# A change to a kernel

A Trainium2 kernel in raw Bass for eight cores. Each change is traced through the code before it is run; then its result is given, and at the end why.

## The inputs

From the reference program:

~~~python
kernel_name = 'mk_xattn_seq_d1_seqx_r8_f6de38'
~~~

The reference program's inputs, by name, type and shape, before any split over the cores:

~~~text
x: float32 [32, 56, 512]
ctx_4096: float32 [32, 1500, 512]
mask_BxS2_ik0: int32 [32, 1500]
L0_xattn_Wq: float32 [512, 512]
L0_xattn_bq: float32 [512]
L0_xattn_Wk: float32 [512, 512]
L0_xattn_bk: float32 [512]
L0_xattn_Wv: float32 [512, 512]
L0_xattn_bv: float32 [512]
L0_xattn_Wo: float32 [512, 512]
L0_xattn_bo: float32 [512]
L0_xattn_ln_g: float32 [512]
L0_xattn_ln_b: float32 [512]
~~~

## The kernel

This version passes the check below. Parts that the changes do not touch are left out, as marked.

~~~python
from contextlib import ExitStack
import concourse.bass as bass
from concourse import mybir
F32 = mybir.dt.float32
F32R = mybir.dt.float32r
I32 = mybir.dt.int32
ALU = mybir.AluOpType
ACT = mybir.ActivationFunctionType
AX = mybir.AxisListType
P = 128
B_ALL, L, S, D = 32, 56, 1500, 512
CORES = 8
B = B_ALL // CORES
NH, HD = 32, 16
KT = D // P
NG = 4
T = B * NG
SC = 125
NCH = S // SC
NP = 6
SP_ = S // NP
NQ = 3
SQ = S // NQ
NV = 3
NR = 3
DH = D // 2
NJ = 4
PW = 2 * L
HW = NJ * PW
NX = B * L
NT = 2
TR = NX // NT
SH = 4
NSH = NCH // SH
NPR = 6
KR = 96
EPS = 1e-5
MASKED = -3.0e38
FLOOR = -1.0e38
N_CONST = P + 4 + 3 * KT
def build_program(nc, ctxT, maskT, xT, x_rows, wqT, wkT, wvT, woT, constants, bo, ln_g, ln_b, out):
    with ExitStack() as ctx:
        def sb(name, shape, dt=F32):
            return ctx.enter_context(nc.sbuf_tensor(name + "_sb", shape, dt))
        def psum(name, shape):
            return ctx.enter_context(nc.psum_tensor(name, shape, F32))
        def sem(name):
            return ctx.enter_context(nc.semaphore(name))
        kk = sb("kk", [P, NJ, S], F32R)
        k_hi = sb("k_hi", [P, S], F32R)
        k_lo = sb("k_lo", [P, S], F32R)
        p_ring = sb("p_ring", [P, NPR, NCH, PW])
        v_sb = sb("v_sb", [P, NCH, D])
        q_nat = sb("q_nat", [P, 2, NG, B, L], F32R)
        q32 = sb("q32", [P, NG, NJ, L])
        qt = sb("qt", [P, 2, NJ, 2, L], F32R)
        p_sum = sb("p_sum", [P, 2, NJ, PW])
        m_raw = sb("m_raw", [P, 2])
        m3 = sb("m3", [P, 2, 3], F32R)
        ident_r = sb("ident_r", [P, PW], F32R)
        o_rec = sb("o_rec", [P, PW])
        o_mul = sb("o_mul", [P, PW])
        o_even = sb("o_even", [P, L])
        att = sb("att", [P, NG, NX])
        ones = sb("ones", [P, 32])
        const_sb = sb("const", [P, N_CONST])
        ident = const_sb[:, 0:P]
        head_mask = const_sb[:, P:P + 2]
        even_mask, odd_mask = const_sb[:, P + 2:P + 3], const_sb[:, P + 3:P + 4]
        bq_sb, bk_sb, bv_sb = (const_sb[:, at:at + KT] for at in range(P + 4, N_CONST, KT))
        eps = sb("eps", [P, 1])
        first_root = sb("first_root", [P, 1])
        stats = sb("stats", [P, NT, 6])
# ... lines 74 to 83 left out
        with ExitStack() as pieces:
            raw = pieces.enter_context(nc.sbuf_tensor("raw_sb", [P, NR, KT, SP_], F32))
# ... lines 86 to 106 left out
        ps_rows = psum("ps_rows", [P, NQ, 512])
# ... lines 108 to 126 left out
        out_stored = sem("out_stored")
        consts_set = sem("consts_set")
        rows_set = sem("rows_set")
        ident_ready = sem("ident_ready")
        wk_hi_ready = sem("wk_hi_ready")
        wk_lo_ready = sem("wk_lo_ready")
        wv_hi_ready = sem("wv_hi_ready")
# ... lines 134 to 149 left out
        rows_done = sem("rows_done")
        raw_max_ready = sem("raw_max_ready")
        max_hi_ready = sem("max_hi_ready")
        max_ready = sem("max_ready")
        max_turned = sem("max_turned")
        max_row_ready = sem("max_row_ready")
        keys_done = sem("keys_done")
        exp_done = sem("exp_done")
        sum_ready = sem("sum_ready")
# ... lines 159 to 177 left out
        LAST = T - 1
        LO_V = (0, 1, 3, 5)
        def low_split(b, i):
            if b == 0:
                if i in LO_V:
                    return c_lo_ready_v, LO_V.index(i) + 1
                return c_lo_ready, (2, 4).index(i) + 1
            return c_lo_ready, 2 + (b - 1) * NP + i + 1
        def parts(t):
            if t == 0:
                return ("k", 0), ("k", 1), ("v", 0), ("k", 2), ("v", 1), ("v", 2)
            return ("k", 0), ("k", 1), ("k", 2), ("v", 0), ("v", 1), ("v", 2)
        def part_bank(t, kind, i):
            return (ps_k, ps_v)[parts(t).index((kind, i)) % 2]
        def bank_taken(t, kind, i):
            n = parts(t).index((kind, i))
            if n < 2 and t == 0:
                return None
            u, (was, j) = (t, parts(t)[n - 2]) if n >= 2 else (t - 1, parts(t - 1)[n + 4])
            return (k_lo_ready, u * NQ + j + 1) if was == "k" else (v_ready, u * NV + j + 1)
        def last_sum(j, i):
            return p_sum[0:SC, LAST % 2, j] if i == 0 else p_sum[0:SC, (LAST + 1) % 2, 2 * (j - 2) + i - 1]
        block = ctx.enter_context(nc.Block())
        @block.sync
        def _(sp):
            def load_piece(b, i):
                if b or i >= NR:
                    before, j = divmod(b * NP + i - NR, NP)
                    sp.wait_ge(c_hi_ready, before * NP + j + 1)
                    sp.wait_ge(*low_split(before, j))
                sp.dma_start(raw[:, i % NR], ctxT[b, i]).then_inc(raw_loaded[i % NR], 16)
            def load_queries(b):
                sp.wait_ge(qt_ready, b * NG)
                for j in range(NJ):
                    for s, half in enumerate((0, 0, 1)):
                        sp.dma_start(q32[32 * s:32 * s + 32, :, j],
                                     q_nat[32 * j:32 * j + 32, half, :, b].bitcast(F32)).then_inc(q32_loaded, 16)
            def load_keys(t, j):
                sp.wait_ge(k_lo_ready, (t + 1) * NQ)
                if t:
                    sp.wait_ge(keys_done, ((t - 1) * NJ + j + 1) * NSH)
                if t % NG == 0 and t:
                    mask_row(t // NG, j)
                rows = slice(32 * j, 32 * j + 32)
                sp.dma_start(kk[0:32, j].bitcast(F32), k_hi[rows].bitcast(F32)).then_inc(kk_loaded[j], 16)
                sp.dma_start(kk[32:64, j].bitcast(F32), k_lo[rows].bitcast(F32)).then_inc(kk_loaded[j], 16)
                sp.dma_start(kk[64:96, j].bitcast(F32), k_hi[rows].bitcast(F32)).then_inc(kk_loaded[j], 16)
            def mask_row(b, j):
                sp.dma_start(kk[KR:KR + 1, j].bitcast(F32),
                             kk[100 + b:101 + b, 0].bitcast(F32)).then_inc(mask_row_loaded[j], 16)
# ... lines 228 to 244 left out
            for j in range(NJ):
                sp.dma_start(kk[KR:KR + 1, j].bitcast(F32), mask_bias[0:1]).then_inc(mask_row_loaded[j], 16)
            sp.wait_ge(mask_loaded, 32)
            for j in range(NJ):
# ... lines 249 to 281 left out
        def _(pe):
            def project_q():
                pe.wait_ge(x_loaded, 16)
                pe.wait_ge(wq_loaded, 16)
                for g in range(NG):
                    for k in range(KT):
                        mm = nc.tensor.matmul(q_banks[g][:, 0:NX], wq_raw[:, k, g * P:(g + 1) * P],
                                              x_raw[:, k], start=(k == 0), stop=(k == KT - 1))
                    mm.then_inc(qproj_done, 1)
            def project_k(t, q, steps=range(KT)):
                b, g = divmod(t, NG)
                if steps[0] == 0:
                    if g == 0:
                        for i in (2 * q, 2 * q + 1):
                            pe.wait_ge(c_hi_ready, b * NP + i + 1)
                            pe.wait_ge(*low_split(b, i))
                    if q == 0 and t < 2:
                        pe.wait_ge(wk_lo_ready, t + 1)
                    if bank_taken(t, "k", q):
                        pe.wait_ge(*bank_taken(t, "k", q))
                bank = part_bank(t, "k", q)[:, 0:SQ]
                keys = slice(q * SQ, (q + 1) * SQ)
                for k in steps:
                    nc.tensor.matmul(bank, wk_hi[:, g, k], c_hi[:, k, keys], start=(k == 0), stop=False)
                    nc.tensor.matmul(bank, wk_hi[:, g, k], c_lo[:, k, keys], start=False, stop=False)
                    mm = nc.tensor.matmul(bank, wk_lo[:, g, k], c_hi[:, k, keys], start=False,
                                          stop=(k == KT - 1))
                if steps[-1] == KT - 1:
                    mm.then_inc(kproj_done, 1)
            def project_v(t, first, end):
                g = t % NG
                h = g // 2
                for step in range(first, end):
                    n, c, k = step // 8, step // 4 % 2, step % 4
                    if step % 8 == 0:
                        if t == 0 and n == 0:
                            pe.wait_ge(wv_lo_ready, 1)
                        if t == 2 and n == 0:
                            pe.wait_ge(wv_lo_last_ready, 1)
                        if bank_taken(t, "v", n):
                            pe.wait_ge(*bank_taken(t, "v", n))
                    at = ((g % 2) * 2 * NV + 2 * n + c) * SC
                    keys = slice(at, at + SC)
                    bank = part_bank(t, "v", n)[0:SC, c * DH:(c + 1) * DH]
                    hi, lo = c_hi[:, k, keys], c_lo[:, k, keys]
                    nc.tensor.matmul(bank, hi, wv_hi[:, h, k], start=(k == 0), stop=False)
                    nc.tensor.matmul(bank, hi, wv_lo[:, h, k], start=False, stop=False)
                    mm = nc.tensor.matmul(bank, lo, wv_hi[:, h, k], start=False, stop=(k == KT - 1))
                    if step % 8 == 7:
                        mm.then_inc(vproj_done, 1)
            def score_rows(u):
                t, j = divmod(u, NJ)
                pe.wait_ge(kk_loaded[j], 48 * (t + 1))
                pe.wait_ge(mask_row_loaded[j], 16 * (t // NG + 1))
                if j == 0:
                    pe.wait_ge(qt_ready, t + 1)
                if t == 0:
                    pe.wait_ge(q_raw_ready, NG)
                    pe.wait_ge(rows_set, 1)
                if u:
                    pe.wait_ge(max_row_ready, u)
                q = qt[0:KR + 1, t % 2, j].rearrange("p h l -> p (h l)")
                for c in range(NQ):
                    mm = nc.tensor.matmul(ps_rows[0:PW, c, 0:SQ], q, kk[0:KR + 1, j, c * SQ:(c + 1) * SQ],
                                          start=True, stop=True)
                mm.then_inc(rows_done, 1)
            def turn_max(u):
                pe.wait_ge(max_ready, u + 1)
                nc.tensor.matmul(ps_rows[0:3, 0, 0:PW], m3[0:PW, u % 2], ident_r[0:PW],
                                 start=True, stop=True).then_inc(max_turned, 1)
            def score_keys(u, i):
                t, j = divmod(u, NJ)
                n = u * NSH + i
                if i == 0:
                    pe.wait_ge(max_row_ready, u + 1)
                if n >= 2:
                    pe.wait_ge(exp_done, n - 1)
                q = qt[0:KR + 3, t % 2, j].rearrange("p h l -> p (h l)")
                for c in range(SH):
                    at = (i * SH + c) * SC
                    mm = nc.tensor.matmul(ps_keys[n % 2][0:SC, c * PW:(c + 1) * PW], kk[0:KR + 3, j, at:at + SC], q,
                                          start=True, stop=True)
                mm.then_inc(keys_done, 1)
            def times_v(t, i=None):
                g = t % NG
                if i is None:
                    pe.wait_ge(exp_done, (t + 1) * NJ * NSH)
                else:
                    pe.wait_ge(exp_done, ((t + 1) * NJ - 1) * NSH + i + 1)
                if i is None or i == 0:
                    if t:
                        pe.wait_ge(mul_ready, t)
                    if g % 2 == 0:
                        pe.wait_ge(v_ready, (t + 2) * NV)
                    elif t == LAST:
                        pe.wait_ge(v_ready, T * NV)
                for c in range(NCH) if i is None else range(i * SH, (i + 1) * SH):
                    for j in range(NJ):
                        at = g * P + 32 * j
                        nc.tensor.matmul(
                            ps_o[32 * j:32 * j + 32, 0:PW], v_sb[0:SC, c, at:at + 32],
                            p_ring[0:SC, (t * NJ + j) % NPR, c],
                            start=(c == 0), stop=(c == NCH - 1), skip_group_check=True)
            def denominators(t):
                if t == LAST:
                    pe.wait_ge(tail_sum_ready, 2)
                    for j in range(2):
                        nc.tensor.matmul(
                            ps_o[32 * j:32 * j + 32, PW:2 * PW], ones[0:SC, 0:32],
                            p_sum[0:SC, t % 2, j], start=True, stop=True, skip_group_check=True)
                    for j in range(2, NJ):
                        for i in range(NSH):
                            pe.wait_ge(sum_ready, t * NJ + (j - 2) * NSH + i + 1)
                            mm = nc.tensor.matmul(
                                ps_o[32 * j:32 * j + 32, PW:2 * PW], ones[0:SC, 0:32], last_sum(j, i),
                                start=(i == 0), stop=(i == NSH - 1), skip_group_check=True)
                else:
                    pe.wait_ge(sum_ready, (t + 1) * NJ)
                    for j in range(NJ):
                        mm = nc.tensor.matmul(
                            ps_o[32 * j:32 * j + 32, PW:2 * PW], ones[0:SC, 0:32],
                            p_sum[0:SC, t % 2, j], start=True, stop=True, skip_group_check=True)
                mm.then_inc(pv_done, 1)
            def out_product(i, g):
                if i == 0 and g == 0:
                    pe.wait_ge(wo_loaded, 32)
                    pe.wait_ge(v_ready, T * NV - 1)
                if i == 1 and g == 0:
                    pe.wait_ge(v_ready, T * NV)
                if i == 1:
                    pe.wait_ge(att_ready, T - NG + g + 1)
                mm = nc.tensor.matmul(out_banks[i][0:TR, :], att[:, g, i * TR:(i + 1) * TR],
                                      wo_out[:, g], start=(g == 0), stop=(g == NG - 1))
                if g == NG - 1:
                    mm.then_inc(out_done, 1)
            project_k(0, 0)
            project_k(0, 1)
            project_v(0, 0, 8)
            project_k(0, 2)
            project_v(0, 8, 16)
            project_q()
            project_v(0, 16, 24)
            pe.wait_ge(consts_set, 1)
            pe.wait_ge(ident_ready, 1)
            project_k(1, 0)
            score_rows(0)
            project_k(1, 1)
            turn_max(0)
            project_k(1, 2, range(0, 2))
            score_keys(0, 0)
            score_keys(0, 1)
            score_rows(1)
            project_k(1, 2, range(2, 4))
            project_v(1, 0, 3)
            score_keys(0, 2)
            turn_max(1)
            project_v(1, 3, 5)
            score_keys(1, 0)
            score_keys(1, 1)
            score_rows(2)
            project_v(1, 5, 10)
            score_keys(1, 2)
            turn_max(2)
            project_v(1, 10, 12)
            score_keys(2, 0)
            score_keys(2, 1)
            score_rows(3)
            project_v(1, 12, 17)
            score_keys(2, 2)
            turn_max(3)
            project_v(1, 17, 19)
            score_keys(3, 0)
            score_keys(3, 1)
            score_rows(4)
            project_v(1, 19, 24)
            score_keys(3, 2)
            for t in range(2, LAST):
                u = (t - 1) * NJ
                turn_max(u)
                project_k(t, 0, range(0, 2))
                score_keys(u, 0)
                score_keys(u, 1)
                score_rows(u + 1)
                project_k(t, 0, range(2, 4))
                project_k(t, 1)
                score_keys(u, 2)
                turn_max(u + 1)
                project_k(t, 2, range(0, 2))
                score_keys(u + 1, 0)
                score_keys(u + 1, 1)
                score_rows(u + 2)
                project_k(t, 2, range(2, 4))
                times_v(t - 2)
                denominators(t - 2)
                score_keys(u + 1, 2)
                turn_max(u + 2)
                project_v(t, 0, 2)
                score_keys(u + 2, 0)
                score_keys(u + 2, 1)
                score_rows(u + 3)
                project_v(t, 2, 12)
                score_keys(u + 2, 2)
                turn_max(u + 3)
                project_v(t, 12, 14)
                score_keys(u + 3, 0)
                score_keys(u + 3, 1)
                score_rows(u + 4)
                project_v(t, 14, 24)
                score_keys(u + 3, 2)
            u = (LAST - 1) * NJ
            turn_max(u)
            project_k(LAST, 0, range(0, 2))
            score_keys(u, 0)
            score_keys(u, 1)
            score_rows(u + 1)
            project_k(LAST, 0, range(2, 4))
            project_k(LAST, 1)
            score_keys(u, 2)
            turn_max(u + 1)
            project_k(LAST, 2, range(0, 2))
            score_keys(u + 1, 0)
            score_keys(u + 1, 1)
            score_rows(u + 2)
            project_k(LAST, 2, range(2, 4))
            times_v(LAST - 2)
            denominators(LAST - 2)
            score_keys(u + 1, 2)
            turn_max(u + 2)
            project_v(LAST, 0, 2)
            score_keys(u + 2, 0)
            score_keys(u + 2, 1)
            score_rows(u + 3)
            project_v(LAST, 2, 8)
            score_keys(u + 2, 2)
            turn_max(u + 3)
            project_v(LAST, 8, 10)
            score_keys(u + 3, 0)
            score_keys(u + 3, 1)
            score_rows(u + 4)
            project_v(LAST, 10, 16)
            score_keys(u + 3, 2)
            u = LAST * NJ
            turn_max(u)
            project_v(LAST, 16, 18)
            score_keys(u, 0)
            score_keys(u, 1)
            score_rows(u + 1)
            project_v(LAST, 18, 24)
            score_keys(u, 2)
            turn_max(u + 1)
            out_product(0, 0)
            score_keys(u + 1, 0)
            score_keys(u + 1, 1)
            score_rows(u + 2)
            times_v(LAST - 1)
            denominators(LAST - 1)
            score_keys(u + 1, 2)
            turn_max(u + 2)
            out_product(0, 1)
            score_keys(u + 2, 0)
            score_keys(u + 2, 1)
            score_rows(u + 3)
            out_product(0, 2)
            out_product(0, 3)
            out_product(1, 0)
            score_keys(u + 2, 2)
            turn_max(u + 3)
            out_product(1, 1)
            for i in range(NSH):
                score_keys(u + 3, i)
            for i in range(NSH):
                times_v(LAST, i)
            denominators(LAST)
            out_product(1, 2)
            out_product(1, 3)
        @block.scalar
        def _(act):
            def split_hi(b, i):
                act.wait_ge(raw_loaded[i % NR], (b * 2 + i // NR + 1) * 16)
                if b:
                    act.wait_ge(kproj_done, (b * NG - 1) * NQ + i // 2 + 1)
                    if i >= NV:
                        act.wait_ge(vproj_done, (b * NG - 1) * NV + i - NV + 1)
                nc.scalar.copy(c_hi[:, :, i * SP_:(i + 1) * SP_], raw[:, i % NR]).then_inc(c_hi_ready, 1)
            def evict_k_hi(t, q):
                g = t % NG
                act.wait_ge(kproj_done, t * NQ + q + 1)
                if t and q == 0:
                    for j in range(NJ):
                        act.wait_ge(kk_loaded[j], 48 * t)
                nc.scalar.activation(k_hi[:, q * SQ:(q + 1) * SQ], part_bank(t, "k", q)[:, 0:SQ], ACT.Identity,
                                     bias=bk_sb[:, g:g + 1]).then_inc(k_hi_ready, 1)
            def evict_v(t, n):
                g = t % NG
                act.wait_ge(vproj_done, t * NV + n + 1)
                if t >= NG and g % 2 == 0 and n == 0:
                    act.wait_ge(pv_done, t - 2)
                if t == 1 and n == 0:
                    act.wait_ge(mask_loaded, 32)
                    for j in range(NJ):
                        act.wait_ge(mask_row_loaded[j], 16)
                c = (g % 2) * 2 * NV + 2 * n
                half = slice((g // 2) * DH, (g // 2 + 1) * DH)
                nc.scalar.copy(v_sb[0:SC, c:c + 2, half], part_bank(t, "v", n)[0:SC, :].rearrange(
                    "p (c n) -> p c n", c=2)).then_inc(v_ready, 1)
            def evict_max(u):
                t, j = divmod(u, NJ)
                act.wait_ge(max_turned, u + 1)
                nc.scalar.copy(qt[KR:KR + 3, t % 2, j], ps_rows[0:3, 0, 0:PW].rearrange(
                    "p (h l) -> p h l", h=2)).then_inc(max_row_ready, 1)
            def exps(u, parts_of_unit):
                if u >= NPR:
                    act.wait_ge(pv_done, (u - NPR) // NJ + 1)
                for i in parts_of_unit:
                    n = u * NSH + i
                    act.wait_ge(keys_done, n + 1)
                    nc.scalar.activation(p_ring[0:SC, u % NPR, i * SH:(i + 1) * SH],
                                         ps_keys[n % 2][0:SC, 0:SH * PW].rearrange("p (c n) -> p c n", c=SH),
                                         ACT.Exp).then_inc(exp_done, 1)
            AB, C = (0, 1), (2,)
            def split_wk_hi(i):
                groups = (slice(0, 1), slice(1, NG))[i]
                act.wait_ge(wk_loaded[i], 16)
                nc.scalar.copy(wk_hi[:, groups], wk_raw[:, groups]).then_inc(wk_hi_ready, 1)
            def split_wv_hi(h):
                act.wait_ge(wv_loaded[h], 16)
                nc.scalar.copy(wv_hi[:, h], wv_raw[:, h]).then_inc(wv_hi_ready, 1)
            split_wk_hi(0)
            split_hi(0, 0)
# ... lines 611 to 613 left out
            split_hi(0, 3)
            act.wait_ge(consts_loaded, 16)
            evict_k_hi(0, 0)
            split_hi(0, 4)
# ... lines 618 to 623 left out
            for g in range(NG):
                act.wait_ge(q_raw_ready, g + 1)
                nc.scalar.copy(q_nat[:, 0, g], q_raw[:, g].rearrange("p (b l) -> p b l", b=B)).then_inc(q_hi_ready, 1)
            act.wait_ge(q_hi_ready, NG)
            for j in range(NJ):
                nc.scalar.copy(q32[0:32, :, j], q_nat[32 * j:32 * j + 32, 0, :, 0].bitcast(F32)).then_inc(q32_set_act, 1)
            for j in range(2):
                nc.scalar.copy(q32[32:64, :, j], q_nat[32 * j:32 * j + 32, 0, :, 0].bitcast(F32)).then_inc(q32_set_act, 1)
            evict_v(0, 2)
            split_wv_hi(1)
            act.wait_ge(wk_lo_ready, 2)
            act.wait_ge(wv_lo_last_ready, 1)
            evict_k_hi(1, 0)
            evict_max(0)
            evict_k_hi(1, 1)
            exps(0, AB)
            evict_k_hi(1, 2)
            evict_max(1)
            exps(0, C)
            exps(1, AB)
            evict_v(1, 0)
            evict_max(2)
            exps(1, C)
            exps(2, AB)
            evict_v(1, 1)
            evict_max(3)
            exps(2, C)
            exps(3, AB)
            evict_v(1, 2)
            for t in range(2, LAST):
                b, g = divmod(t, NG)
                u = (t - 1) * NJ
                ahead = g == NG - 1 and b < B - 1
                evict_max(u)
                exps(u - 1, C)
                if g == 0:
                    split_hi(b, 5)
                exps(u, AB)
                evict_k_hi(t, 0)
                if ahead:
                    split_hi(b + 1, 0)
                evict_k_hi(t, 1)
                evict_max(u + 1)
                exps(u, C)
                exps(u + 1, AB)
                if ahead:
                    split_hi(b + 1, 1)
                evict_k_hi(t, 2)
                if ahead:
                    split_hi(b + 1, 2)
                evict_max(u + 2)
                exps(u + 1, C)
                exps(u + 2, AB)
                evict_v(t, 0)
                if ahead:
                    split_hi(b + 1, 3)
                evict_max(u + 3)
                exps(u + 2, C)
                exps(u + 3, AB)
                evict_v(t, 1)
                if ahead:
                    split_hi(b + 1, 4)
                evict_v(t, 2)
            u = (LAST - 1) * NJ
            evict_max(u)
            exps(u - 1, C)
            exps(u, AB)
            evict_k_hi(LAST, 0)
            evict_k_hi(LAST, 1)
            evict_max(u + 1)
            exps(u, C)
            exps(u + 1, AB)
            evict_k_hi(LAST, 2)
            evict_max(u + 2)
            exps(u + 1, C)
            exps(u + 2, AB)
            evict_max(u + 3)
            exps(u + 2, C)
            evict_v(LAST, 0)
            exps(u + 3, AB)
            u = LAST * NJ
            evict_max(u)
            exps(u - 1, C)
            evict_v(LAST, 1)
            exps(u, AB)
            evict_max(u + 1)
            evict_v(LAST, 2)
            exps(u, C)
            exps(u + 1, AB)
            evict_max(u + 2)
            exps(u + 1, C)
            exps(u + 2, AB)
            evict_max(u + 3)
            exps(u + 2, C)
            exps(u + 3, AB)
            exps(u + 3, C)
            act.wait_ge(consts_set, 1)
            nc.scalar.activation(first_root[:, :], eps[:, :], ACT.Sqrt)
            def root(i):
                act.wait_ge(mv_ready, i + 1)
                nc.scalar.activation(std[0:TR, i:i + 1], mv[0:TR, i, 1:2], ACT.Sqrt,
                                     bias=eps[0:TR, :]).then_inc(std_ready, 1)
            root(0)
            act.wait_ge(nmean_ready, 1)
            act.wait_ge(rstd_ready, 1)
            nc.scalar.activation(y[0:TR, 0], y[0:TR, 0], ACT.Identity, bias=nmean[0:TR, :],
                                 scale=rstd[0:TR, 0:1]).then_inc(yn_ready, 1)
            root(1)
        @block.vector
        def _(dve):
            def split_lo(i):
                dve.wait_ge(c_hi_ready, i + 1)
                keys = slice(i * SP_, (i + 1) * SP_)
                nc.vector.tensor_tensor(c_lo[:, :, keys], raw[:, i % NR], c_hi[:, :, keys].bitcast(F32),
                                        ALU.subtract).then_inc(c_lo_ready_v, 1)
            def evict_k_lo(t, q):
                g = t % NG
                cols = slice(q * SQ, (q + 1) * SQ)
                dve.wait_ge(k_hi_ready, t * NQ + q + 1)
                nc.vector.scalar_tensor_tensor(
                    out=k_lo[:, cols], in0=part_bank(t, "k", q)[:, 0:SQ], scalar=bk_sb[:, g:g + 1],
                    in1=k_hi[:, cols].bitcast(F32), op0=ALU.add, op1=ALU.subtract).then_inc(k_lo_ready, 1)
            def row_max(u):
                m = m_raw[0:PW, u % 2:u % 2 + 1]
                hi = m3[0:PW, u % 2, 1:2]
                dve.wait_ge(rows_done, u + 1)
                nc.vector.tensor_reduce(m, ps_rows[0:PW, :, 0:SQ], AX.XY, ALU.max).then_inc(raw_max_ready, 1)
                dve.wait_ge(raw_max_ready, u + 1)
                nc.vector.tensor_scalar(hi, m, FLOOR, None, ALU.max).then_inc(max_hi_ready, 1)
                dve.wait_ge(max_hi_ready, u + 1)
                nc.vector.scalar_tensor_tensor(out=m3[0:PW, u % 2, 2:3], in0=m, scalar=FLOOR, in1=hi.bitcast(F32),
                                               op0=ALU.max, op1=ALU.subtract).then_inc(max_ready, 1)
            def chunk_sum(u):
                t, j = divmod(u, NJ)
                dve.wait_ge(exp_done, (u + 1) * NSH)
                if t >= 2 and j == 0:
                    dve.wait_ge(pv_done, t - 1)
                nc.vector.tensor_reduce(p_sum[0:SC, t % 2, j], p_ring[0:SC, u % NPR].rearrange("p c n -> p n c"),
                                        AX.X, ALU.add).then_inc(sum_ready, 1)
            def part_sum(j, i):
                u = LAST * NJ + j
                dve.wait_ge(exp_done, u * NSH + i + 1)
                if i == 1:
                    dve.wait_ge(pv_done, LAST)
                nc.vector.tensor_reduce(last_sum(j, i), p_ring[0:SC, u % NPR, i * SH:(i + 1) * SH].rearrange("p c n -> p n c"),
                                        AX.X, ALU.add).then_inc(sum_ready, 1)
            def normalise(t):
                b, g = divmod(t, NG)
                dve.wait_ge(pv_done, t + 1)
                nc.vector.reciprocal(o_rec[:, :], ps_o[:, PW:2 * PW]).then_inc(rec_ready, 1)
                dve.wait_ge(rec_ready, t + 1)
                nc.vector.tensor_tensor(o_mul[:, :], ps_o[:, 0:PW], o_rec[:, :], ALU.mult).then_inc(mul_ready, 1)
                dve.wait_ge(mul_ready, t + 1)
                nc.vector.tensor_scalar(o_even[:, :], o_mul[:, 0:L], even_mask, bv_sb[:, g:g + 1],
                                        ALU.mult, ALU.add).then_inc(even_ready, 1)
                dve.wait_ge(even_ready, t + 1)
                nc.vector.scalar_tensor_tensor(
                    out=att[:, g, b * L:(b + 1) * L], in0=o_mul[:, L:PW], scalar=odd_mask,
                    in1=o_even[:, :], op0=ALU.mult, op1=ALU.add).then_inc(att_ready, 1)
            def split_wk_lo(i):
                groups = (slice(0, 1), slice(1, NG))[i]
                dve.wait_ge(wk_hi_ready, i + 1)
                nc.vector.tensor_tensor(wk_lo[:, groups], wk_raw[:, groups], wk_hi[:, groups].bitcast(F32),
                                        ALU.subtract).then_inc(wk_lo_ready, 1)
            nc.vector.memset(ones[:, :], 1.0)
            nc.vector.memset(eps[:, :], EPS)
            nc.vector.memset(m3[:, :, :].bitcast(F32), 1.0).then_inc(consts_set, 1)
            split_wk_lo(0)
            split_lo(0)
            split_lo(1)
            dve.wait_ge(wv_hi_ready, 1)
            nc.vector.tensor_tensor(wv_lo[:, 0], wv_raw[:, 0], wv_hi[:, 0].bitcast(F32),
                                    ALU.subtract).then_inc(wv_lo_ready, 1)
            split_lo(3)
            dve.wait_ge(consts_loaded, 16)
            evict_k_lo(0, 0)
            nc.vector.tensor_copy(ident_r[:, :], ident[:, 0:PW]).then_inc(ident_ready, 1)
            split_lo(5)
            dve.wait_ge(mask_loaded, 16)
            nc.vector.tensor_scalar(mask_bias, mask_i, 0, MASKED, ALU.is_equal, ALU.mult).then_inc(mask_ready, 1)
            evict_k_lo(0, 1)
            evict_k_lo(0, 2)
            split_wk_lo(1)
            for g in range(NG):
                dve.wait_ge(qproj_done, g + 1)
                nc.vector.tensor_scalar(q_raw[:, g], q_banks[g][:, 0:NX], bq_sb[:, g:g + 1], HD ** -0.5,
                                        ALU.add, ALU.mult).then_inc(q_raw_ready, 1)
            for g in range(NG):
                dve.wait_ge(q_hi_ready, g + 1)
                nc.vector.tensor_tensor(q_nat[:, 1, g], q_raw[:, g].rearrange("p (b l) -> p b l", b=B),
                                        q_nat[:, 0, g].bitcast(F32), ALU.subtract).then_inc(q_lo_ready, 1)
            for j in range(2, NJ):
                nc.vector.tensor_copy(q32[32:64, :, j], q_nat[32 * j:32 * j + 32, 0, :, 0].bitcast(F32)).then_inc(
                    q32_set_dve, 1)
            dve.wait_ge(q_lo_ready, NG)
            for j in range(NJ):
                nc.vector.tensor_copy(q32[64:96, :, j], q_nat[32 * j:32 * j + 32, 1, :, 0].bitcast(F32)).then_inc(
                    q32_set_dve, 1)
            row_max(0)
            evict_k_lo(1, 0)
            evict_k_lo(1, 1)
            row_max(1)
            evict_k_lo(1, 2)
            chunk_sum(0)
            row_max(2)
            chunk_sum(1)
            row_max(3)
            chunk_sum(2)
            row_max(4)
            for t in range(2, T):
                u = (t - 1) * NJ
                chunk_sum(u - 1)
                row_max(u + 1)
                evict_k_lo(t, 0)
                evict_k_lo(t, 1)
                chunk_sum(u)
                row_max(u + 2)
                evict_k_lo(t, 2)
                chunk_sum(u + 1)
                row_max(u + 3)
                normalise(t - 2)
                chunk_sum(u + 2)
                row_max(u + 4)
            def tile_sum(i):
                dve.wait_ge(out_done, i + 1)
                dve.wait_ge(xb_ready, 1)
                nc.vector.tensor_tensor(y[0:TR, i], out_banks[i][0:TR, :], y[0:TR, i], ALU.add).then_inc(y_ready, 1)
                dve.wait_ge(y_ready, i + 1)
                nc.vector.bn_stats(stats[0:TR, i], y[0:TR, i]).then_inc(stats_ready, 1)
                dve.wait_ge(stats_ready, i + 1)
                nc.vector.bn_aggr(mv[0:TR, i], stats[0:TR, i]).then_inc(mv_ready, 1)
            def root_inverse(i):
                dve.wait_ge(std_ready, i + 1)
                nc.vector.reciprocal(rstd[0:TR, i:i + 1], std[0:TR, i:i + 1]).then_inc(rstd_ready, 1)
            u = LAST * NJ
            chunk_sum(u - 1)
            row_max(u + 1)
            row_max(u + 2)
            normalise(LAST - 1)
            tile_sum(0)
            row_max(u + 3)
            for j in range(2, NJ):
                for i in range(NSH):
                    part_sum(j, i)
            root_inverse(0)
            dve.wait_ge(rstd_ready, 1)
            nc.vector.scalar_tensor_tensor(
                out=nmean[0:TR, :], in0=mv[0:TR, 0, 0:1], scalar=-1.0, in1=rstd[0:TR, 0:1],
                op0=ALU.mult, op1=ALU.mult).then_inc(nmean_ready, 1)
# ... lines 873 to 886 left out
        def _(pool):
            def split_lo(b, i):
                pool.wait_ge(c_hi_ready, b * NP + i + 1)
                keys = slice(i * SP_, (i + 1) * SP_)
                nc.gpsimd.tensor_tensor(c_lo[:, :, keys], raw[:, i % NR], c_hi[:, :, keys].bitcast(F32),
                                        ALU.subtract).then_inc(c_lo_ready, 1)
            def query_blocks(t):
# ... lines 894 to 899 left out
                if t >= 2:
                    pool.wait_ge(keys_done, (t - 1) * NJ * NSH)
                nc.gpsimd.tensor_tensor(
                    qt[0:KR, t % 2], q32[0:KR, g].unsqueeze(2).to_broadcast([KR, NJ, 2, L]),
                    head_mask[0:KR].unsqueeze(1).unsqueeze(3).to_broadcast([KR, NJ, 2, L]),
                    ALU.mult).then_inc(qt_ready, 1)
            nc.gpsimd.memset(qt[KR:KR + 3, :, :, :, :].bitcast(F32), 1.0)
            nc.gpsimd.memset(kk[KR:KR + 3, :, :].bitcast(F32), -1.0).then_inc(rows_set, 1)
            pool.wait_ge(rows_set, 1)
            split_lo(0, 2)
# ... lines 910 to 928 left out
            for j in range(2):
                u = LAST * NJ + j
                part = p_ring[0:SC, u % NPR]
                pool.wait_ge(exp_done, (u + 1) * NSH)
                if j == 0:
                    pool.wait_ge(pv_done, LAST - 1)
# ... lines 935 to 949 left out
def kernel(x, ctx_4096, mask_BxS2_ik0, L0_xattn_Wq, L0_xattn_bq, L0_xattn_Wk, L0_xattn_bk,
# ... lines 951 to 954 left out
    def c(a):
        return np.ascontiguousarray(a)
    def weight(w):
        return c(np.asarray(w).T.reshape(KT, P, D).transpose(1, 0, 2).reshape(P, KT * D))
    def column(v):
        return c(np.asarray(v).reshape(KT, P).T)
# ... lines 961 to 982 left out
    ap = {n: nc.dram_tensor(n, a.shape, mybir.dt.from_np(a.dtype), kind="ExternalInput").ap()
          for n, a in in_maps[0].items()}
    out = nc.dram_tensor("out", (NX, D), F32, kind="ExternalOutput").ap()
# ... lines 986 to 990 left out
~~~

## The check

Each version is built for the chip and then run in the instruction-level simulator with its race detector on. The run must end, and the outputs must be finite and agree with the reference within bounds. A version can fail by a data race, a semaphore race, a deadlock, NaN or inf, wrong values, a read of memory that it has not written, or a refusal by the build. The simulator fills memory that was never written with NaN and refuses most reads of bytes that still belong to an earlier tile.

## Change 1, to the kernel above

~~~diff
--- before.py
+++ after.py
@@ -56,8 +56,7 @@
         qt = sb("qt", [P, 2, NJ, 2, L], F32R)
         p_sum = sb("p_sum", [P, 2, NJ, PW])
         m_raw = sb("m_raw", [P, 2])
-        m3 = sb("m3", [P, 2, 3], F32R)
-        ident_r = sb("ident_r", [P, PW], F32R)
+        m2 = sb("m2", [P, 2, 2], F32R)
         o_rec = sb("o_rec", [P, PW])
         o_mul = sb("o_mul", [P, PW])
         o_even = sb("o_even", [P, L])
@@ -127,7 +126,6 @@
         out_stored = sem("out_stored")
         consts_set = sem("consts_set")
         rows_set = sem("rows_set")
-        ident_ready = sem("ident_ready")
         wk_hi_ready = sem("wk_hi_ready")
         wk_lo_ready = sem("wk_lo_ready")
         wv_hi_ready = sem("wv_hi_ready")
@@ -151,7 +149,6 @@
         raw_max_ready = sem("raw_max_ready")
         max_hi_ready = sem("max_hi_ready")
         max_ready = sem("max_ready")
-        max_turned = sem("max_turned")
         max_row_ready = sem("max_row_ready")
         keys_done = sem("keys_done")
         exp_done = sem("exp_done")
@@ -339,21 +336,17 @@
                     pe.wait_ge(q_raw_ready, NG)
                     pe.wait_ge(rows_set, 1)
                 if u:
-                    pe.wait_ge(max_row_ready, u)
+                    pe.wait_ge(raw_max_ready, u)
                 q = qt[0:KR + 1, t % 2, j].rearrange("p h l -> p (h l)")
                 for c in range(NQ):
                     mm = nc.tensor.matmul(ps_rows[0:PW, c, 0:SQ], q, kk[0:KR + 1, j, c * SQ:(c + 1) * SQ],
                                           start=True, stop=True)
                 mm.then_inc(rows_done, 1)
-            def turn_max(u):
-                pe.wait_ge(max_ready, u + 1)
-                nc.tensor.matmul(ps_rows[0:3, 0, 0:PW], m3[0:PW, u % 2], ident_r[0:PW],
-                                 start=True, stop=True).then_inc(max_turned, 1)
             def score_keys(u, i):
                 t, j = divmod(u, NJ)
                 n = u * NSH + i
                 if i == 0:
-                    pe.wait_ge(max_row_ready, u + 1)
+                    pe.wait_ge(max_row_ready, 32 * (u + 1))
                 if n >= 2:
                     pe.wait_ge(exp_done, n - 1)
                 q = qt[0:KR + 3, t % 2, j].rearrange("p h l -> p (h l)")
@@ -422,130 +415,110 @@
             project_q()
             project_v(0, 16, 24)
             pe.wait_ge(consts_set, 1)
-            pe.wait_ge(ident_ready, 1)
             project_k(1, 0)
             score_rows(0)
             project_k(1, 1)
-            turn_max(0)
-            project_k(1, 2, range(0, 2))
+            score_rows(1)
+            project_k(1, 2)
             score_keys(0, 0)
             score_keys(0, 1)
-            score_rows(1)
-            project_k(1, 2, range(2, 4))
             project_v(1, 0, 3)
             score_keys(0, 2)
-            turn_max(1)
-            project_v(1, 3, 5)
+            score_rows(2)
+            project_v(1, 3, 7)
             score_keys(1, 0)
             score_keys(1, 1)
-            score_rows(2)
-            project_v(1, 5, 10)
+            project_v(1, 7, 10)
             score_keys(1, 2)
-            turn_max(2)
-            project_v(1, 10, 12)
+            score_rows(3)
+            project_v(1, 10, 14)
             score_keys(2, 0)
             score_keys(2, 1)
-            score_rows(3)
-            project_v(1, 12, 17)
+            project_v(1, 14, 17)
             score_keys(2, 2)
-            turn_max(3)
-            project_v(1, 17, 19)
+            score_rows(4)
+            project_v(1, 17, 21)
             score_keys(3, 0)
             score_keys(3, 1)
-            score_rows(4)
-            project_v(1, 19, 24)
+            project_v(1, 21, 24)
             score_keys(3, 2)
             for t in range(2, LAST):
                 u = (t - 1) * NJ
-                turn_max(u)
-                project_k(t, 0, range(0, 2))
+                score_rows(u + 1)
+                project_k(t, 0)
                 score_keys(u, 0)
                 score_keys(u, 1)
-                score_rows(u + 1)
-                project_k(t, 0, range(2, 4))
-                project_k(t, 1)
+                project_k(t, 1, range(0, 3))
                 score_keys(u, 2)
-                turn_max(u + 1)
-                project_k(t, 2, range(0, 2))
+                score_rows(u + 2)
+                project_k(t, 1, range(3, 4))
+                project_k(t, 2)
                 score_keys(u + 1, 0)
                 score_keys(u + 1, 1)
-                score_rows(u + 2)
-                project_k(t, 2, range(2, 4))
                 times_v(t - 2)
                 denominators(t - 2)
                 score_keys(u + 1, 2)
-                turn_max(u + 2)
-                project_v(t, 0, 2)
+                score_rows(u + 3)
+                project_v(t, 0, 7)
                 score_keys(u + 2, 0)
                 score_keys(u + 2, 1)
-                score_rows(u + 3)
-                project_v(t, 2, 12)
+                project_v(t, 7, 12)
                 score_keys(u + 2, 2)
-                turn_max(u + 3)
-                project_v(t, 12, 14)
+                score_rows(u + 4)
+                project_v(t, 12, 19)
                 score_keys(u + 3, 0)
                 score_keys(u + 3, 1)
-                score_rows(u + 4)
-                project_v(t, 14, 24)
+                project_v(t, 19, 24)
                 score_keys(u + 3, 2)
             u = (LAST - 1) * NJ
-            turn_max(u)
-            project_k(LAST, 0, range(0, 2))
+            score_rows(u + 1)
+            project_k(LAST, 0)
             score_keys(u, 0)
             score_keys(u, 1)
-            score_rows(u + 1)
-            project_k(LAST, 0, range(2, 4))
-            project_k(LAST, 1)
+            project_k(LAST, 1, range(0, 3))
             score_keys(u, 2)
-            turn_max(u + 1)
-            project_k(LAST, 2, range(0, 2))
+            score_rows(u + 2)
+            project_k(LAST, 1, range(3, 4))
+            project_k(LAST, 2)
             score_keys(u + 1, 0)
             score_keys(u + 1, 1)
-            score_rows(u + 2)
-            project_k(LAST, 2, range(2, 4))
             times_v(LAST - 2)
             denominators(LAST - 2)
             score_keys(u + 1, 2)
-            turn_max(u + 2)
-            project_v(LAST, 0, 2)
+            score_rows(u + 3)
+            project_v(LAST, 0, 5)
             score_keys(u + 2, 0)
             score_keys(u + 2, 1)
-            score_rows(u + 3)
-            project_v(LAST, 2, 8)
+            project_v(LAST, 5, 8)
             score_keys(u + 2, 2)
-            turn_max(u + 3)
-            project_v(LAST, 8, 10)
+            score_rows(u + 4)
+            project_v(LAST, 8, 13)
             score_keys(u + 3, 0)
             score_keys(u + 3, 1)
-            score_rows(u + 4)
-            project_v(LAST, 10, 16)
+            project_v(LAST, 13, 16)
             score_keys(u + 3, 2)
             u = LAST * NJ
-            turn_max(u)
-            project_v(LAST, 16, 18)
+            score_rows(u + 1)
+            project_v(LAST, 16, 21)
             score_keys(u, 0)
             score_keys(u, 1)
-            score_rows(u + 1)
-            project_v(LAST, 18, 24)
+            project_v(LAST, 21, 24)
             score_keys(u, 2)
-            turn_max(u + 1)
+            score_rows(u + 2)
             out_product(0, 0)
+            out_product(0, 1)
             score_keys(u + 1, 0)
             score_keys(u + 1, 1)
-            score_rows(u + 2)
             times_v(LAST - 1)
             denominators(LAST - 1)
             score_keys(u + 1, 2)
-            turn_max(u + 2)
-            out_product(0, 1)
-            score_keys(u + 2, 0)
-            score_keys(u + 2, 1)
             score_rows(u + 3)
             out_product(0, 2)
             out_product(0, 3)
+            score_keys(u + 2, 0)
+            score_keys(u + 2, 1)
             out_product(1, 0)
             score_keys(u + 2, 2)
-            turn_max(u + 3)
             out_product(1, 1)
             for i in range(NSH):
                 score_keys(u + 3, i)
@@ -584,11 +557,13 @@
                 half = slice((g // 2) * DH, (g // 2 + 1) * DH)
                 nc.scalar.copy(v_sb[0:SC, c:c + 2, half], part_bank(t, "v", n)[0:SC, :].rearrange(
                     "p (c n) -> p c n", c=2)).then_inc(v_ready, 1)
-            def evict_max(u):
+            def lay_max(u):
                 t, j = divmod(u, NJ)
-                act.wait_ge(max_turned, u + 1)
-                nc.scalar.copy(qt[KR:KR + 3, t % 2, j], ps_rows[0:3, 0, 0:PW].rearrange(
-                    "p (h l) -> p h l", h=2)).then_inc(max_row_ready, 1)
+                act.wait_ge(max_ready, u + 1)
+                for s in range(2):
+                    act.dma_start(
+                        qt[KR + 1 + s:KR + 2 + s, t % 2, j].bitcast(F32).rearrange("p h l -> p (h l)"),
+                        m2[0:PW, u % 2, s:s + 1].bitcast(F32)).then_inc(max_row_ready, 16)
             def exps(u, parts_of_unit):
                 if u >= NPR:
                     act.wait_ge(pv_done, (u - NPR) // NJ + 1)
@@ -634,89 +609,77 @@
             act.wait_ge(wk_lo_ready, 2)
             act.wait_ge(wv_lo_last_ready, 1)
             evict_k_hi(1, 0)
-            evict_max(0)
+            lay_max(0)
             evict_k_hi(1, 1)
-            exps(0, AB)
             evict_k_hi(1, 2)
-            evict_max(1)
-            exps(0, C)
-            exps(1, AB)
+            lay_max(1)
+            exps(0, range(NSH))
             evict_v(1, 0)
-            evict_max(2)
-            exps(1, C)
-            exps(2, AB)
+            lay_max(2)
+            exps(1, range(NSH))
+            lay_max(3)
             evict_v(1, 1)
-            evict_max(3)
-            exps(2, C)
-            exps(3, AB)
+            exps(2, range(NSH))
+            lay_max(4)
             evict_v(1, 2)
+            exps(3, range(NSH))
             for t in range(2, LAST):
                 b, g = divmod(t, NG)
                 u = (t - 1) * NJ
                 ahead = g == NG - 1 and b < B - 1
-                evict_max(u)
-                exps(u - 1, C)
                 if g == 0:
                     split_hi(b, 5)
+                lay_max(u + 1)
+                evict_k_hi(t, 0)
                 exps(u, AB)
-                evict_k_hi(t, 0)
                 if ahead:
                     split_hi(b + 1, 0)
+                exps(u, C)
                 evict_k_hi(t, 1)
-                evict_max(u + 1)
-                exps(u, C)
+                lay_max(u + 2)
+                evict_k_hi(t, 2)
                 exps(u + 1, AB)
                 if ahead:
                     split_hi(b + 1, 1)
-                evict_k_hi(t, 2)
-                if ahead:
                     split_hi(b + 1, 2)
-                evict_max(u + 2)
                 exps(u + 1, C)
+                lay_max(u + 3)
                 exps(u + 2, AB)
                 evict_v(t, 0)
                 if ahead:
                     split_hi(b + 1, 3)
-                evict_max(u + 3)
                 exps(u + 2, C)
+                lay_max(u + 4)
+                evict_v(t, 1)
                 exps(u + 3, AB)
-                evict_v(t, 1)
                 if ahead:
                     split_hi(b + 1, 4)
                 evict_v(t, 2)
+                exps(u + 3, C)
             u = (LAST - 1) * NJ
-            evict_max(u)
-            exps(u - 1, C)
+            lay_max(u + 1)
+            evict_k_hi(LAST, 0)
+            exps(u, range(NSH))
+            evict_k_hi(LAST, 1)
+            lay_max(u + 2)
+            evict_k_hi(LAST, 2)
+            exps(u + 1, range(NSH))
+            lay_max(u + 3)
+            exps(u + 2, range(NSH))
+            evict_v(LAST, 0)
+            lay_max(u + 4)
+            exps(u + 3, range(NSH))
+            u = LAST * NJ
+            evict_v(LAST, 1)
+            lay_max(u + 1)
             exps(u, AB)
-            evict_k_hi(LAST, 0)
-            evict_k_hi(LAST, 1)
-            evict_max(u + 1)
-            exps(u, C)
-            exps(u + 1, AB)
-            evict_k_hi(LAST, 2)
-            evict_max(u + 2)
-            exps(u + 1, C)
-            exps(u + 2, AB)
-            evict_max(u + 3)
-            exps(u + 2, C)
-            evict_v(LAST, 0)
-            exps(u + 3, AB)
-            u = LAST * NJ
-            evict_max(u)
-            exps(u - 1, C)
-            evict_v(LAST, 1)
-            exps(u, AB)
-            evict_max(u + 1)
             evict_v(LAST, 2)
             exps(u, C)
-            exps(u + 1, AB)
-            evict_max(u + 2)
-            exps(u + 1, C)
-            exps(u + 2, AB)
-            evict_max(u + 3)
-            exps(u + 2, C)
-            exps(u + 3, AB)
-            exps(u + 3, C)
+            lay_max(u + 2)
+            exps(u + 1, range(NSH))
+            lay_max(u + 3)
+            exps(u + 2, range(NSH))
+            exps(u + 3, range(NSH))
             act.wait_ge(consts_set, 1)
             nc.scalar.activation(first_root[:, :], eps[:, :], ACT.Sqrt)
             def root(i):
@@ -745,13 +708,13 @@
                     in1=k_hi[:, cols].bitcast(F32), op0=ALU.add, op1=ALU.subtract).then_inc(k_lo_ready, 1)
             def row_max(u):
                 m = m_raw[0:PW, u % 2:u % 2 + 1]
-                hi = m3[0:PW, u % 2, 1:2]
+                hi = m2[0:PW, u % 2, 0:1]
                 dve.wait_ge(rows_done, u + 1)
                 nc.vector.tensor_reduce(m, ps_rows[0:PW, :, 0:SQ], AX.XY, ALU.max).then_inc(raw_max_ready, 1)
                 dve.wait_ge(raw_max_ready, u + 1)
                 nc.vector.tensor_scalar(hi, m, FLOOR, None, ALU.max).then_inc(max_hi_ready, 1)
                 dve.wait_ge(max_hi_ready, u + 1)
-                nc.vector.scalar_tensor_tensor(out=m3[0:PW, u % 2, 2:3], in0=m, scalar=FLOOR, in1=hi.bitcast(F32),
+                nc.vector.scalar_tensor_tensor(out=m2[0:PW, u % 2, 1:2], in0=m, scalar=FLOOR, in1=hi.bitcast(F32),
                                                op0=ALU.max, op1=ALU.subtract).then_inc(max_ready, 1)
             def chunk_sum(u):
                 t, j = divmod(u, NJ)
@@ -786,8 +749,7 @@
                 nc.vector.tensor_tensor(wk_lo[:, groups], wk_raw[:, groups], wk_hi[:, groups].bitcast(F32),
                                         ALU.subtract).then_inc(wk_lo_ready, 1)
             nc.vector.memset(ones[:, :], 1.0)
-            nc.vector.memset(eps[:, :], EPS)
-            nc.vector.memset(m3[:, :, :].bitcast(F32), 1.0).then_inc(consts_set, 1)
+            nc.vector.memset(eps[:, :], EPS).then_inc(consts_set, 1)
             split_wk_lo(0)
             split_lo(0)
             split_lo(1)
@@ -797,7 +759,6 @@
             split_lo(3)
             dve.wait_ge(consts_loaded, 16)
             evict_k_lo(0, 0)
-            nc.vector.tensor_copy(ident_r[:, :], ident[:, 0:PW]).then_inc(ident_ready, 1)
             split_lo(5)
             dve.wait_ge(mask_loaded, 16)
             nc.vector.tensor_scalar(mask_bias, mask_i, 0, MASKED, ALU.is_equal, ALU.mult).then_inc(mask_ready, 1)
@@ -821,29 +782,29 @@
                     q32_set_dve, 1)
             row_max(0)
             evict_k_lo(1, 0)
+            row_max(1)
             evict_k_lo(1, 1)
-            row_max(1)
             evict_k_lo(1, 2)
+            row_max(2)
             chunk_sum(0)
-            row_max(2)
+            row_max(3)
             chunk_sum(1)
-            row_max(3)
+            row_max(4)
             chunk_sum(2)
-            row_max(4)
             for t in range(2, T):
                 u = (t - 1) * NJ
+                row_max(u + 1)
                 chunk_sum(u - 1)
-                row_max(u + 1)
                 evict_k_lo(t, 0)
+                row_max(u + 2)
                 evict_k_lo(t, 1)
+                evict_k_lo(t, 2)
                 chunk_sum(u)
-                row_max(u + 2)
-                evict_k_lo(t, 2)
-                chunk_sum(u + 1)
                 row_max(u + 3)
                 normalise(t - 2)
+                chunk_sum(u + 1)
+                row_max(u + 4)
                 chunk_sum(u + 2)
-                row_max(u + 4)
             def tile_sum(i):
                 dve.wait_ge(out_done, i + 1)
                 dve.wait_ge(xb_ready, 1)
@@ -856,12 +817,12 @@
                 dve.wait_ge(std_ready, i + 1)
                 nc.vector.reciprocal(rstd[0:TR, i:i + 1], std[0:TR, i:i + 1]).then_inc(rstd_ready, 1)
             u = LAST * NJ
+            row_max(u + 1)
             chunk_sum(u - 1)
-            row_max(u + 1)
             row_max(u + 2)
             normalise(LAST - 1)
+            row_max(u + 3)
             tile_sum(0)
-            row_max(u + 3)
             for j in range(2, NJ):
                 for i in range(NSH):
                     part_sum(j, i)
~~~

### Trace

1. The diff in order.
 - Buffers: `m3` [P,2,3] and `ident_r` go, and `m2` [P,2,2] comes (F32R). Space shrinks.
 - Semaphores `ident_ready` and `max_turned` go.
 - PE `score_rows`: the wait becomes `raw_max_ready, u`. `turn_max` goes. `score_keys` waits `max_row_ready, 32 * (u + 1)`.
 - PE schedule: `score_rows(u+1)` now stands before `score_keys(u, ...)`, and the pieces of `project_k`, `project_v` and `out_product` are cut anew.
 - ACT: `evict_max` becomes `lay_max`, two DMAs from columns of `m2` into rows 97 and 98 of `qt`, each adding 16 to `max_row_ready`. The `exps` order moves.
 - DVE: `row_max` writes `m2`. The memset of `m3` and the `ident_r` copy go, and `consts_set` moves to the `eps` memset. `row_max` and `chunk_sum` move.

2. Contents of the rows. Formerly column 0 of `m3` was 1.0 and rewrote row 96 of `qt`. Does row 96 still hold 1.0? Pool runs `nc.gpsimd.memset(qt[KR:KR + 3, ...], 1.0)` over rows 96 to 98 and then increments `rows_set`, and `query_blocks` writes only `qt[0:KR]`. Row 96 stays 1.0 against the mask row of `kk`. Rows 97 and 98 meet -1.0 in `kk`, so high and low maxima are subtracted as before. Both `m2` columns of a slot are written before `max_ready` rises, so `lay_max` reads no unwritten byte.

3. DMA operands. The source `m2[0:112, u%2, s:s+1]` has 112 elements, and the destination is one partition with 2*56 = 112 contiguous elements. Both are viewed as F32, both in SBUF, and ACT is an HWDGE issuer. The destination does not step partitions in a later dimension. The descriptors are 4 bytes each, slow but few. The Trainium skill does not say that a [112,1] to [1,112] copy is refused; that is a small residual risk.

4. PSUM reuse. `score_rows(u+1)` overwrites `ps_rows`, last read by `tensor_reduce` of unit u, whose increment makes `raw_max_ready` u+1. `score_rows(u+1)` waits exactly u+1. No other reader of `ps_rows` remains between `score_rows(u)` and `score_rows(u+1)`, so this closes.

5. Reuse of `m_raw` and `m2`. Can `row_max(u+2)` overwrite slot u%2 while the DMA of unit u reads it? `row_max(2)` waits `rows_done` 3, from `score_rows(2)`, issued after `score_keys(0,2)`. `score_keys(0,0)` waits for `max_row_ready` 32. The ordering thus rests wholly on that 32 meaning that both DMAs of unit 0 have landed. The same holds in the middle: `score_rows(u+2)` follows `score_keys(u,2)`. The meaning of the count needs its own step.

6. Reuse of `qt` rows 97 and 98. Slot (t%2, j) was last read by `score_keys(u-8, ...)`. `lay_max(u)` waits `max_ready` u+1, which follows `score_rows(u)`, placed after those matmuls in PE order; the tensor-engine page says MATMULs complete in program order. `score_rows` reads `qt[0:97]`, so it does not touch rows 97 and 98. `lay_max(0)` is behind the Pool memset through the `rows_set` wait of `score_rows(0)`.

7. Does the new order deadlock at the start? PE: `project_k(1,0)`, `score_rows(0)`, `project_k(1,1)`, `score_rows(1)`, `project_k(1,2)`. The last waits `k_lo_ready` 4, from `evict_k_lo(1,0)`, which follows only `row_max(0)` on DVE. ACT `lay_max(0)` needs `max_ready` 1, then `evict_k_hi(1,1)` and `(1,2)` need `kproj_done` 5 and 6, both reachable. `score_keys(0,2)` needs `exp_done` 1; ACT reaches `exps(0)` after `lay_max(1)`, whose `max_ready` 2 comes from `score_rows(1)`, already issued. `score_keys(1,1)` needs `exp_done` 3, which `exps(0, range(NSH))` gives before `evict_v(1,0)`.

8. Deadlock in the middle, t = 2, u = 4. `score_rows(5)` needs `raw_max_ready` 5. `score_keys(4,2)`, n = 14, needs `exp_done` 13, from `exps(4, AB)` after `evict_k_hi(2,0)`; that needs `kk_loaded[3]` 96, gated on `keys_done` 12 from `score_keys(3,2)`. `row_max(6)` needs `score_rows(6)`, which follows `score_keys(4,2)` without needing `evict_k_lo(2,1)`. `exps(6)` needs `pv_done` 1, from `denominators(0)`, whose `sum_ready` 4 is `chunk_sum(3)`. At the end, `normalise(14)` needs `denominators(14)`, whose `sum_ready` 60 is `chunk_sum(59)` earlier on DVE. `tile_sum(0)` needs `out_product(0,3)`, behind `score_rows(63)`, with no wait on later DVE work. No cycle appears in the printed lines; `query_blocks` is partly left out.

9. Now the count. Which increments can meet `pe.wait_ge(max_row_ready, 32)` in `score_keys(0,0)`? `lay_max(0)` contributes 16 + 16. Is `lay_max(1)` held until those have landed? Its only wait is `act.wait_ge(max_ready, u + 1)` = 2. That comes from `row_max(1)`, which needs `rows_done` 2 from `score_rows(1)`. On PE `score_rows(1)` waits for `raw_max_ready` 1, `kk_loaded[1]` and the mask row, and stands before `score_keys(0,0)`. Nothing in this chain waits on `max_row_ready`. Between the two calls ACT runs `evict_k_hi(1,1)` and `evict_k_hi(1,2)`, which need `kproj_done` 5 and 6; both projections also stand before `score_keys(0,0)`. Those copies take time but are no wait on the DMA.

10. So four DMAs may be in flight on one semaphore. The Trainium skill's DMA page says completion is not FIFO per issuing engine, and that with two DMAs in flight on one semaphore a wait can pass before the earlier has landed, because the later one's partial increments fill the count. With one engine of unit 0 late, 31 increments of unit 0 plus one of unit 1 give 32. Sharing the ACT queue therefore does not order them.

11. Is this only at the start? At t = 2, `lay_max(5)` needs `max_ready` 6, from `score_rows(5)`, placed before `score_keys(4,0)`, the first waiter for `max_row_ready` 160 of `lay_max(4)`. The same holds at the end: `score_rows(u+3)` precedes `score_keys(u+2,0)`. In the old order `score_rows(u)` waited `max_row_ready, u`; that wait went. The surrounding code keeps one semaphore per slot, `raw_loaded[i % NR]` and `kk_loaded[j]`; the new one is a single stream.

12. Weighing. Values, space and progress close. The one fault is that the waits of `score_keys` on `max_row_ready` can be met by increments of the next unit's DMAs, from the first unit on. It would also open steps 5 and the read of rows 97 and 98 to a data race, but the ambiguous wait comes before both. The forecast is a report of a semaphore race on `max_row_ready`; the doubt is whether the detector counts DMAs of one queue as ordered.

Verdict before the run: it fails with a semaphore race (chance of passing: 17 in 100).

### Result

The version failed with a semaphore race.

~~~text
SemaphoreRace: Activation (I-4820) increments semaphore 151:max_row_ready from 32 to 48 and is not ordered after PE (I-719)'s wait for it >= 32, which can be met by Activation (I-4813) (incremented it to 16), Activation (I-4814) (incremented it to 32) and also by Activation (I-4814) (incremented it to 32) and this update: on hardware the wait may pass after either.
~~~

## Trying a fix

Steps 9 to 11 found it: `score_keys(0,0)` waits for `max_row_ready` 32, met by I-4813 and I-4814 of `lay_max(0)`; the update to 48 is `lay_max(1)`'s first DMA. At most two units are in flight, so one semaphore per `u % 2` suffices.

~~~diff
--- before.py
+++ after.py
@@ -150,5 +150,5 @@
         max_hi_ready = sem("max_hi_ready")
         max_ready = sem("max_ready")
-        max_row_ready = sem("max_row_ready")
+        max_row_ready = [sem(f"max_row_ready{i}") for i in range(2)]
         keys_done = sem("keys_done")
         exp_done = sem("exp_done")
@@ -347,5 +347,5 @@
                 n = u * NSH + i
                 if i == 0:
-                    pe.wait_ge(max_row_ready, 32 * (u + 1))
+                    pe.wait_ge(max_row_ready[u % 2], 32 * (u // 2 + 1))
                 if n >= 2:
                     pe.wait_ge(exp_done, n - 1)
@@ -564,5 +564,5 @@
                     act.dma_start(
                         qt[KR + 1 + s:KR + 2 + s, t % 2, j].bitcast(F32).rearrange("p h l -> p (h l)"),
-                        m2[0:PW, u % 2, s:s + 1].bitcast(F32)).then_inc(max_row_ready, 16)
+                        m2[0:PW, u % 2, s:s + 1].bitcast(F32)).then_inc(max_row_ready[u % 2], 16)
             def exps(u, parts_of_unit):
                 if u >= NPR:
~~~

`lay_max(u+2)` needs `score_rows(u+2)`, which stands after the wait in `score_keys(u,0)` everywhere in the PE order, so the next increments of a slot follow its wait. The same chain guards `m2`. Unit u brings its slot to 32 * (u // 2 + 1). The change freed two semaphores and the patch adds one. What remains is a left-out use of `max_row_ready` or a fault elsewhere in the new order that the first report hid; both look unlikely. Chance of passing: 87 in 100.

The patched version passed the check.

The run confirms that two alternating semaphores pass the check; the patched version was not run on a chip. The patch cures the fault: each count has one meaning, and no wait is added. It gives up no overlap or part of the change, only one semaphore more. Another place to mend is a wait on `max_row_ready` in `lay_max(u)` or `score_rows(u)` for unit u - 1, which would hold the next unit back.

## Why change 1 failed

The rule is the one of the Trainium skill's DMA page that step 10 uses: a wait on a semaphore shared by two DMAs in flight can pass on increments of the later one. The skill adds that stale data was measured on trn2 in such a case. A chip could thus read old values in rows 97 and 98 of `qt`.

Before the change ACT copies raised the count, and `evict_max(u+1)` needed `turn_max(u+1)`, issued after `score_keys(u,0)` had waited.

The trace in hindsight. The forecast was right. Steps 9 and 10 decided it, and they hold. Step 10's 31 + 1 is the chip's per-engine count, since 112 elements allow 16 engines; the message counts whole DMAs. The result settles two doubts: the build accepted the [112,1] to [1,112] copy of step 3, and the detector does not take the increments of these DMAs of one ACT queue on one semaphore as ordered, the doubt of step 12. Step 8 named `query_blocks` as partly left out; the verdict did not rest on it. The patched version keeps the buffer chains of steps 5 and 6, and that of step 5 now rests on an unambiguous count.

To carry over. When engine copies that counted on a semaphore become DMAs and the consumer's schedule lets the next unit start earlier, check that the next unit's increments of that semaphore are ordered after the previous unit's wait, or after the increments which that wait counts. Where neither holds, give each unit in flight its own semaphore, and make the same check for the next use of each one.
